# A change to a kernel

A Trainium2 kernel in raw Bass. Each change is traced through the code before it is run; then its result is given, and at the end why.

## The inputs

The reference program's inputs, by name, type and shape:

~~~text
x: float32 [10000, 512]
src: int32 [2500]
dst: int32 [2500]
edge_attr_64: float32 [2500, 64]
L0_gnn_W_conv: float32 [512, 128]
L0_gnn_b_conv: float32 [128]
L0_gnn_W_lin: float32 [128, 512]
L0_gnn_b_lin: float32 [512]
L1_gnn_W_self: float32 [3, 512, 512]
L1_gnn_W_neigh: float32 [3, 512, 512]
L1_gnn_b: float32 [3, 512]
L2_gnn_W1: float32 [1088, 512]
L2_gnn_b1: float32 [512]
L2_gnn_W2: float32 [512, 512]
L2_gnn_b2: float32 [512]
L2_gnn_W3: float32 [1024, 512]
L2_gnn_b3: float32 [512]
L2_gnn_W4: float32 [512, 512]
L2_gnn_b4: float32 [512]
L2_gnn_gamma: float32 [512]
L2_gnn_beta: float32 [512]
L3_gnn_W_l: float32 [512, 512]
L3_gnn_b_l: float32 [512]
L3_gnn_W_r: float32 [512, 512]
L3_gnn_gamma: float32 [512]
L3_gnn_beta: float32 [512]
~~~

## The kernel

This version passes the check below. Parts that the changes do not touch are left out, as marked.

~~~python
from contextlib import ExitStack
import concourse.bass as bass
from concourse import mybir
P = 128
F32 = mybir.dt.float32
F16 = mybir.dt.float16
BF16 = mybir.dt.bfloat16
I32 = mybir.dt.int32
ALU = mybir.AluOpType
ACT = mybir.ActivationFunctionType
AX = mybir.AxisListType
ADD, SUB, MUL, MAX, MIN, POW = ALU.add, ALU.subtract, ALU.mult, ALU.max, ALU.min, ALU.pow
N, D, E, ED, HID = 10000, 512, 2500, 64, 128
# ... lines 14 to 22 left out
FT = NT - ET
# ... lines 24 to 33 left out
LN_EPS, NORM_EPS, BN_EPS = 1e-5, 1e-12, 1e-5
# ... lines 35 to 41 left out
def wait_count(eng, sem, n):
    if not isinstance(n, int) or n > 0:
        eng.wait_ge(sem, n)
# ... lines 45 to 79 left out
def gnn_program(nc, x, src, dst, edge_attr, Wc, bc, Wlin, blin, Wself, Wneigh, bsage, W1, b1, W2, b2,
# ... lines 81 to 104 left out
    NU = len(units)
    def sb(ctx, name, shape, dt=F32):
        return ctx.enter_context(nc.sbuf_tensor(name, shape, dt))
    def ps(ctx, name, shape=(P, D)):
# ... lines 109 to 113 left out
    def sems(phase, names):
        return [sem(f"{phase}_{n}") for n in names.split()]
# ... lines 116 to 121 left out
    slots = sb(top, "slots", [P, NT * D])
    ident = sb(top, "ident", [P, P])
# ... lines 124 to 126 left out
        sb(top, n, [P, ET], I32) for n in ("src_i", "dst_i", "edge_i", "src_s", "dst_s", "vacated_i"))
    zone_slot, home, dis_dst, carry_c = (
        sb(top, n, [P, ET]) for n in ("zone_slot", "home", "dis_dst", "carry_c"))
# ... lines 130 to 133 left out
    minus_half = sb(top, "minus_half", [P, 1])
    minus_one = sb(top, "minus_one", [P, 1])
# ... lines 136 to 152 left out
    def product(pe, out_ap, hi, lo, w, n, nchunks=C, first=True, stop=True):
# ... lines 154 to 165 left out
    def prepare():
        with ExitStack() as ctx:
# ... lines 168 to 171 left out
            inv = sb(ctx, "w_inv", [P, NU], I32)
# ... lines 173 to 232 left out
            zid, made, s_max, s_maxT, s_diag, s_all, s_exp, s_up, s_hi, s_lo = sems(
# ... lines 234 to 236 left out
            (s_in, s_blank, s_cast, s_key, s_sign, s_zones, s_above, s_col, s_tri, s_ready, s_init, s_rec, s_recs, s_dcol,
             s_lineT, s_line, s_ends, s_lines, s_three, s_flag, s_mflag, s_order, s_morder, s_movers, s_ranks,
             s_mover_out, s_mover_in, s_home, s_node_out, s_degree, s_dis, s_link, s_base, s_selT, s_turn, s_sel, s_selout, s_vec, s_vecpart, s_vecout, s_bn,
             s_bnT) = sems(
# ... lines 241 to 248 left out
            def _(sp):
                sp.dma_start(col_i[0:EP, :], dst.rearrange("(p q) -> p q", q=EQ)).then_inc(s_in, 16)
                sp.dma_start(scol_i[0:EP, :], src.rearrange("(p q) -> p q", q=EQ)).then_inc(s_in, 16)
# ... lines 252 to 288 left out
            def _(pool):
# ... lines 290 to 299 left out
                nc.gpsimd.memset(ident[:, :], 0.0).then_inc(zid, 1)
# ... lines 301 to 332 left out
                nc.gpsimd.tensor_tensor(out=dis_dst[:, :], in0=degree[:, :], in1=half[:, :], op=POW).then_inc(s_dis, 1)
# ... lines 334 to 347 left out
            def _(act):
# ... lines 349 to 359 left out
                def turned_out(t):
                    act.wait_ge(s_turn, t + 1)
                    nc.scalar.activation(carry_c[:, t:t + 1], ps_sel[t % 2][:, SELW:SELW + 1], ACT.Copy)
                    nc.scalar.activation(sel[:, t * SELW:(t + 1) * SELW], ps_sel[t % 2][:, 0:SELW],
                                         ACT.Copy).then_inc(s_sel, 1)
# ... lines 365 to 385 left out
            def _(dve):
# ... lines 387 to 508 left out
                nc.vector.tensor_scalar(out=mx_diag[:, :], in0=ident[0:NU, 0:NU], scalar1=mx_col[:, 0:1], scalar2=None,
                                        op0=MUL).then_inc(s_diag, 1)
# ... lines 511 to 576 left out
            def _(pe):
# ... lines 578 to 584 left out
                nc.tensor.transpose(ps_line[0:ET, 0:P], dcol[:, :], ident[:, :]).then_inc(s_lineT, 1)
# ... lines 586 to 595 left out
                nc.tensor.transpose(ps_max[0:NU, 0:P], mx[:, :], ident[:, :]).then_inc(s_maxT, 1)
                pe.wait_ge(s_diag, 1)
                nc.tensor.matmul(ps_max[:, P:P + NU], ones[0:NU, :], mx_diag[:, :], start=True, stop=True).then_inc(s_all, 1)
                for t in range(ET):
# ... lines 600 to 604 left out
                    nc.tensor.matmul(ps_sel[t % 2][:, SELW:SELW + 1], selT[t % 2][:, SELW:SELW + P],
                                     ident[:, P - 1:P], start=True, stop=True).then_inc(s_turn, 1)
                pe.wait_ge(s_bn, 48)
                nc.tensor.transpose(ps_line[:, P:P + 3 * C], bn_rows[:, :], ident[0:3 * C, 0:3 * C]).then_inc(s_bnT, 1)
    class Norm:
        def __init__(self, ctx, name, n=4):
            self.n = n
            self.stats, self.mv, self.ve, self.rstd, self.shift, self.nm = (
                [sb(ctx, f"{name}_{part}{b}", [P, size]) for b in range(n)]
                for part, size in (("st", 6), ("mv", 2), ("ve", 1), ("rs", 1), ("sh", 1), ("nm", 1)))
            self.pause = sb(ctx, f"{name}_pause", [P, 1])
            self.s_stats, self.s_mv, self.s_ve, self.s_rstd, self.s_ready = sems(
                name, "stats mv ve rstd ready")
        def moments(self, dve, in_ap, v):
            nc.vector.bn_stats(self.stats[v.buf(self.n)][:, :], in_ap).then_inc(self.s_stats, 1)
        def aggregate(self, dve, v):
# ... lines 621 to 624 left out
            nc.vector.bn_aggr(self.mv[b][:, :], self.stats[b][:, :]).then_inc(self.s_mv, 1)
        def factors(self, pool, v, s_used):
            b = v.buf(self.n)
            pool.wait_ge(self.s_mv, v.t + 1)
            nc.gpsimd.tensor_tensor(out=self.nm[b][:, :], in0=self.mv[b][:, 0:1], in1=minus_one[:, :], op=MUL)
            nc.gpsimd.tensor_tensor(out=self.ve[b][:, :], in0=self.mv[b][:, 1:2], in1=eps_col[:, :],
                                    op=ADD).then_inc(self.s_ve, 1)
            pool.wait_ge(self.s_ve, v.t + 1)
            wait_count(pool, s_used, v.t + 1 - self.n)
            nc.gpsimd.tensor_tensor(out=self.rstd[b][:, :], in0=self.ve[b][:, :], in1=minus_half[:, :],
                                    op=POW).then_inc(self.s_rstd, 1)
            pool.wait_ge(self.s_rstd, v.t + 1)
            nc.gpsimd.tensor_tensor(out=self.shift[b][:, :], in0=self.nm[b][:, :], in1=self.rstd[b][:, :],
                                    op=MUL).then_inc(self.s_ready, 1)
        def apply(self, out_ap, in_ap, v, func=ACT.Relu):
            b = v.buf(self.n)
            return nc.scalar.activation(out_ap, in_ap, func, scale=self.rstd[b][:, 0:1],
                                        bias=self.shift[b][:, 0:1])
    class PairNorm:
        def __init__(self, ctx, name):
            self.stats, self.mv, self.nm, self.ve, self.rstd, self.shift = (
                [sb(ctx, f"{name}_{part}{b}", [P, 2] + size) for b in range(2)]
                for part, size in (("st", [6]), ("mv", [2]), ("nm", []), ("ve", []), ("rs", []), ("sh", [])))
            self.pause = sb(ctx, f"{name}_pause", [P, 1])
            self.s_stats, self.s_mv, self.s_ve, self.s_rstd, self.s_ready = sems(name, "stats mv ve rstd ready")
        def moments(self, dve, in_ap, g, k, done):
            b = g % 2
            nc.vector.bn_stats(self.stats[b][:, k, :], in_ap).then_inc(self.s_stats, 1)
            dve.wait_ge(self.s_stats, done)
# ... lines 654 to 670 stand in the diff
        def apply(self, out_ap, in_ap, g, k):
            b = g % 2
            return nc.scalar.activation(out_ap, in_ap, ACT.Relu, scale=self.rstd[b][:, k:k + 1],
                                        bias=self.shift[b][:, k:k + 1])
    def gcn_layer():
# ... lines 676 to 682 stand in the diff
        def end_pair(q):
            return [t for t in (2 * q, 2 * q + 1) if t < FT] if q < FP else [FT + 2 * (q - FP), FT + 2 * (q - FP) + 1]
        def rows_done(g, k=1):
            return min(2 * g + k + 1, NT)
        def end_done(q, k=1):
            return min(2 * q + k + 1, FT) if q < FP else 2 * q + k
        with ExitStack() as ctx:
            wc = sb(ctx, "q_wc", [P, C * HID])
            wl = sb(ctx, "q_wl", [HID, D])
# ... lines 692 to 711 stand in the diff
            ps_t = [ps(ctx, f"q_ps_t{k}") for k in range(2)]
            ps_w = [ps(ctx, f"q_ps_w{b}") for b in range(2)]
            ps_x = [ps(ctx, f"q_ps_x{k}") for k in range(2)]
            ps_h = [ps(ctx, f"q_ps_h{k}") for k in range(2)]
# ... lines 716 to 724 stand in the diff
            norm, norm1 = PairNorm(ctx, "q_norm"), PairNorm(ctx, "q_norm1")
            block = ctx.enter_context(nc.Block())
            STEPS = PAIRS_ALL + ZP + 5
            def of_rows(s, lag, stage):
                if 0 <= s - lag < PAIRS_ALL:
                    stage(s - lag)
            def of_end(s, lag, stage):
                if 0 <= s - ZP - lag < FP + ZP:
                    stage(s - ZP - lag)
            @block.sync
            def _(sp):
# ... lines 736 to 738 left out
                sp.dma_start(wl[:, :], Wlin[:, :]).then_inc(s_w, 16)
# ... lines 740 to 742 left out
                for k in range(3):
                    sp.dma_start(bias_l[k:k + 1, :], bias_part[k]).then_inc(s_bias, 16)
                def store_rows(g):
# ... lines 746 to 758 stand in the diff
                        sp.dma_start(slot_rows(x1_d, t), x1[t % 4][:, :]).then_inc(x_out[t % 4], 16)
                def load_sel(q):
                    if q >= FP:
                        for t in end_pair(q):
                            e = t - FT
                            wait_count(sp, s_conv, e - 3)
                            sp.dma_start(sl[e % 4][:, :], sel_d[:, e * SELW + GCN * P:e * SELW + (GCN + 1) * P]).then_inc(
# ... lines 766 to 782 stand in the diff
                    for k, t in enumerate(rows_pair(g)):
                        if g < ZP:
                            landed = zone_in[t - FT]
                        else:
# ... lines 787 to 789 left out
                            if t >= 8:
                                pool.wait_ge(norm.s_stats, rows_done(g - 4, k))
                        nc.gpsimd.indirect_dma_start(
# ... lines 793 to 801 stand in the diff
                        zone_slot[:, e:e + 1], None).then_inc(s_inv, 16)
                def home_slots(e):
                    nc.gpsimd.indirect_dma_start(
# ... lines 805 to 809 left out
                    nc.gpsimd.indirect_dma_start(
                        src_sf[:, e:e + 1], None, slot_d[:, :],
                        bass.IndirectOffsetOnAxis(ap=src_i[:, e:e + 1], axis=0)).then_inc(s_src, 16)
# ... lines 813 to 821 stand in the diff
                        bass.IndirectOffsetOnAxis(ap=src_s[:, e:e + 1], axis=0)).then_inc(m_in[b], 16)
                AHEAD = 4
                FIRST_SLOT, FIRST_SOURCE = ZP, ZP + 21
                for g in range(AHEAD):
                    gather(g)
                for s in range(STEPS):
                    if s + AHEAD < PAIRS_ALL:
                        gather(s + AHEAD)
                    of_rows(s, 0, factors)
                    of_end(s, FINISH, factors1)
# ... lines 832 to 841 left out
                    if s >= PAIRS_ALL + 2:
                        first = 2 * (s - PAIRS_ALL - 2) + (2 if s > PAIRS_ALL + 2 else 0)
                        for e in range(first, min(2 * (s - PAIRS_ALL - 2) + 4, ET)):
                            gather_edges(e)
            @block.vector
            def _(dve):
                def bias():
                    dve.wait_ge(s_brow, 1)
                    nc.vector.tensor_tensor(out=bias_row, in0=ps_x[0][0:1, :], in1=bias_row, op=ADD).then_inc(s_bpart, 1)
# ... lines 851 to 864 left out
                def moments(g, k):
                    tiles = rows_pair(g)
                    if k < len(tiles):
                        t = tiles[k]
                        if g < ZP:
                            dve.wait_ge(zone_in[t - FT], 16)
# ... lines 871 to 876 stand in the diff
                    dve.wait_ge(s_rowsT, rows_done(g))
# ... lines 878 to 889 stand in the diff
                        e = end_pair(q)[k] - FT
                        b = e % 4
                        dve.wait_ge(m_in[b], 16 * (e // 4 + 1))
                        if e:
                            dve.wait_ge(s_carry, e)
# ... lines 895 to 906 stand in the diff
                        b = t % 4
                        dve.wait_ge(s_mm, end_done(q, k))
                        wait_count(dve, x_out[b], 16 * (t // 4))
                        wait_count(dve, s_h1, t - 3)
                        nc.vector.tensor_tensor(out=x1[b][:, :], in0=ps_x[t % 2][:, :], in1=slot(t), op=ADD).then_inc(
# ... lines 912 to 933 stand in the diff
                        bias()
            @block.scalar
            def _(act):
                def normed(g, k):
                    if k < len(rows_pair(g)):
                        act.wait_ge(norm.s_ready, g + 1)
                        wait_count(act, s_turn, rows_done(g - 1, k) if g else 0)
                        norm.apply(h[k][:, :], slot(rows_pair(g)[k]), g, k).then_inc(s_h, 1)
                def turned(g, k):
                    if k < len(rows_pair(g)):
                        act.wait_ge(s_turn, rows_done(g, k))
                        wait_count(act, s_proj, g)
                        part = hT[:, :].rearrange("p (c n) -> p c n", c=C)[:, :, k * P:(k + 1) * P]
                        nc.scalar.activation(part, ps_t[k][:, :].rearrange("p (c n) -> p c n", c=C), ACT.Copy).then_inc(
                            s_hT, 1)
# ... lines 949 to 963 stand in the diff
                        t = end_pair(q)[k]
                        act.wait_ge(norm1.s_ready, q + 1)
                        wait_count(act, s_turn1, t - 1)
                        norm1.apply(h1[t % 2][:, :], x1[t % 4][:, :], q, k).then_inc(s_h1, 1)
                def hi(q):
                    for t in end_pair(q):
                        act.wait_ge(s_turn1, t + 1)
                        nc.scalar.activation(slot_hi(t), ps_h[t % 2][:, :], ACT.Copy, scale=SCALE_LN).then_inc(s_hi, 1)
                for s in range(STEPS):
# ... lines 973 to 975 left out
                    of_end(s, FINISH, lambda q: convolved(q, 0))
                    of_rows(s, 1, lambda g: turned(g, 0))
                    of_rows(s, 1, lambda g: turned(g, 1))
                    of_end(s, FINISH + 1, lambda q: normed1(q, 0))
                    of_end(s, FINISH, lambda q: convolved(q, 1))
                    of_end(s, FINISH + 1, lambda q: normed1(q, 1))
                    of_end(s, FINISH + 1, hi)
            @block.tensor
            def _(pe):
                def bias():
                    pe.wait_ge(s_w, 64)
                    nc.tensor.matmul(ps_x[0][0:1, :], bias_c[:, :], wl[:, :], start=True, stop=True).then_inc(s_brow, 1)
                def nodes():
                    pe.wait_ge(s_node_l, 16)
                    nc.tensor.transpose(ps_h[0][:, 0:FT], node_l[0:FT, :], ident[0:FT, 0:FT]).then_inc(s_nodeT, 1)
                def turn(g, k):
                    if k < len(rows_pair(g)):
                        pe.wait_ge(s_h, rows_done(g, k))
                        wait_count(pe, s_hT, rows_done(g - 1, k) if g else 0)
                        transposes(pe, ps_t[k], h[k]).then_inc(s_turn, 1)
                def project(g):
                    n = len(rows_pair(g))
                    pe.wait_ge(s_hT, rows_done(g))
                    wait_count(pe, s_rows, g - 1)
                    wait_count(pe, s_cT, g - 1)
                    for c in range(C):
                        ins = nc.tensor.matmul(ps_w[g % 2][:, 0:n * P], wc[:, c * HID:(c + 1) * HID],
                                               hT[:, c * 2 * P:c * 2 * P + n * P], start=c == 0, stop=c == C - 1)
                    ins.then_inc(s_proj, 1)
# ... lines 1005 to 1011 stand in the diff
                        e = end_pair(q)[k] - FT
                        if e == 0:
                            pe.wait_ge(s_hT, NT)
                        pe.wait_ge(s_carried, e + 1)
                        nc.tensor.matmul(ps_k[0:1, 0:HID], carry_c[:, e:e + 1], m[e % 4][:, :], start=True,
                                         stop=True).then_inc(s_carry, 1)
                def convolve(q, k):
# ... lines 1019 to 1030 stand in the diff
                    if k < len(end_pair(q)):
                        t = end_pair(q)[k]
                        if t == 0:
                            pe.wait_ge(s_bias, 48)
                        wait_count(pe, s_x1, t - 1)
                        nc.tensor.matmul(ps_x[t % 2][:, :], ones3[:, :], bias_l[:, :], start=True, stop=False)
                        if q < FP:
# ... lines 1038 to 1044 stand in the diff
                        t = end_pair(q)[k]
                        pe.wait_ge(s_h1, t + 1)
                        wait_count(pe, s_lo, t - 1)
                        transposes(pe, ps_h[t % 2], h1[t % 2]).then_inc(s_turn1, 1)
                nodes()
# ... lines 1050 to 1066 stand in the diff
            self.nm = nm
            self.m = [sb(ctx, f"{phase}_m{b}", [P, D]) for b in range(nm)]
            self.sl = [sb(ctx, f"{phase}_sel{b}", [P, P]) for b in range(2)]
            self.s_carry, self.s_carried, self.s_sum, self.s_hi, self.s_lo = sems(
                phase, "carry carried sum ahi alo")
            self.m_in, self.sel_in = pair(phase, "min", nm), pair(phase, "selin")
            self.norm = Norm(ctx, f"{phase}_en", 2) if normed else None
# ... lines 1074 to 1079 left out
        def gather(self, pool, e):
            b = e.buf(self.nm)
            wait_count(pool, self.s_sum, e.t + 1 - self.nm)
# ... lines 1083 to 1085 left out
        def moments(self, dve, e):
            b = e.buf(self.nm)
            dve.wait_ge(self.m_in[b], 16 * (e.uses(self.nm) + 1))
            self.norm.moments(dve, self.m[b][:, :], e)
            self.norm.aggregate(dve, e)
        def normed_rows(self, act, e):
            b = e.buf(self.nm)
            act.wait_ge(self.norm.s_ready, e.t + 1)
            self.norm.apply(self.m[b][:, :], self.m[b][:, :], e).then_inc(self.s_row, 1)
        def carry(self, dve, e):
            b = e.buf(self.nm)
            if self.norm:
                dve.wait_ge(self.s_row, e.t + 1)
            else:
                dve.wait_ge(self.m_in[b], 16 * (e.uses(self.nm) + 1))
            if e.t:
                dve.wait_ge(self.s_carry, e.t)
                nc.vector.tensor_copy(self.m[b][0:1, :], self.ps_c[0:1, :]).then_inc(self.s_carried, 1)
            else:
                nc.vector.memset(self.m[b][0:1, :], 0.0).then_inc(self.s_carried, 1)
# ... lines 1106 to 1122 left out
        def lo(self, dve, e):
# ... lines 1124 to 1127 left out
    def sage_layer(l):
# ... lines 1129 to 1133 left out
        with ExitStack() as ctx:
# ... lines 1135 to 1154 left out
            s_w, s_wn, s_f, s_mm, s_r, s_en, s_em, s_rn, s_h, s_turn, s_hi, s_lo, s_x2, s_h3 = sems(
# ... lines 1156 to 1158 left out
            norm = Norm(ctx, f"{phase}_norm") if final else None
# ... lines 1160 to 1164 left out
            s_slot, s_slot_i = sems(phase, "slot sloti")
# ... lines 1166 to 1225 left out
            def _(pool):
                def factor(v):
                    b = v.buf(2)
                    pool.wait_ge(s_em, v.t + 1)
                    wait_count(pool, s_h, v.t - 1)
                    nc.gpsimd.tensor_tensor(out=rn[b][:, :], in0=em[b][:, :], in1=minus_half[:, :],
                                            op=POW).then_inc(s_rn, 1)
# ... lines 1233 to 1251 left out
            def _(dve):
# ... lines 1253 to 1256 left out
                def z_sum(v):
                    b = v.buf(ng)
                    dve.wait_ge(s_mm, v.t + 1)
# ... lines 1260 to 1278 left out
                def lo(v):
# ... lines 1280 to 1287 left out
                def residual(v):
                    b = v.buf(4)
                    dve.wait_ge(s_h, v.t + 1)
# ... lines 1291 to 1305 left out
            def _(act):
# ... lines 1307 to 1310 left out
                def hi_rows(v):
                    b = v.buf(4)
                    act.wait_ge(s_h, v.t + 1)
                    wait_count(act, turn_out[b], 16 * v.uses(4))
                    nc.scalar.activation(halves16[b][:, 0:D], g[b][:, :], ACT.Copy, scale=scale_out).then_inc(s_hi, 1)
                def normed(v):
                    b = v.buf(nh)
                    act.wait_ge(norm.s_ready, v.t + 1)
                    wait_count(act, s_turn, v.t + 1 - nh)
                    wait_count(act, h_out[b], 16 * v.uses(nh))
                    norm.apply(h3[b][:, :], x1[v.buf(4)][:, :], v).then_inc(s_h3, 1)
                def unit_rows(v):
                    b = v.buf(ng)
                    act.wait_ge(s_rn, v.t + 1)
                    nc.scalar.activation(g[b][:, :], g[b][:, :], ACT.Relu,
                                         scale=rn[v.buf(2)][:, 0:1]).then_inc(s_h, 1)
# ... lines 1327 to 1333 left out
            def _(pe):
                pe.wait_ge(s_w, 32)
                def project(v):
# ... lines 1337 to 1348 left out
                    ins.then_inc(s_mm, 1)
# ... lines 1350 to 1355 left out
    class Mish:
        def __init__(self, ctx, name):
            self.c = [sb(ctx, f"{name}_c{b}", [P, D]) for b in range(2)]
            self.e = sb(ctx, f"{name}_e", [P, D])
            self.s_c, self.s_e, self.s_w, self.s_l, self.s_q, self.s_rw, self.s_u = sems(
# ... lines 1361 to 1392 left out
    def edge_hidden():
        with ExitStack() as ctx:
# ... lines 1395 to 1407 left out
            s_w, s_f, s_wc, s_et, s_eT, s_mm, s_r, s_mt, s_mT = sems("e", "w f wc et eT mm r mt mT")
# ... lines 1409 to 1439 left out
            def _(dve):
# ... lines 1441 to 1453 left out
                def attributes(v):
                    dve.wait_ge(s_et, v.t + 1)
                    wait_count(dve, s_mm, v.t)
                    nc.vector.tensor_copy(eaT[:, :], ps_e[0:ED, 0:P]).then_inc(s_eT, 1)
                def z_sum(v):
                    dve.wait_ge(s_mm, v.t + 1)
# ... lines 1460 to 1468 left out
            def _(act):
                def hi(v):
                    for s in range(2):
                        act.wait_ge(s_turn[s], v.t + 1)
                        wait_count(act, s_mm, v.t - 1)
                        nc.scalar.activation(hT[s][v.buf(2)][:, 0:D], ps_t[s][:, :], ACT.Copy, scale=SCALE_LN)\
                            .then_inc(s_hi[s], 1)
                def copy_m(v):
                    act.wait_ge(s_mt, v.t + 1)
                    wait_count(act, s_out, 16 * v.t)
                    nc.scalar.activation(mT[:, :], ps_m[:, :], ACT.Copy).then_inc(s_mT, 1)
# ... lines 1480 to 1482 left out
            def _(pe):
# ... lines 1484 to 1495 left out
                def hidden(v):
# ... lines 1497 to 1502 left out
                    product(pe, ps_1[b][:, :], lambda c: hT[c // C][b][:, (c % C) * P:(c % C + 1) * P],
                            lambda c: hT[c // C][b][:, D + (c % C) * P:D + (c % C + 1) * P], w1, D,
                            nchunks=2 * C, first=False).then_inc(s_mm, 1)
# ... lines 1506 to 1510 left out
    def edge_messages():
        with ExitStack() as ctx:
# ... lines 1513 to 1525 left out
            s_w, s_f, s_mm, s_r, s_carry, s_carried, s_sum, s_aT, s_mm3, s_tot = sems(
# ... lines 1527 to 1532 left out
            def _(sp):
# ... lines 1534 to 1538 left out
                def load(v):
                    b = v.buf(2)
                    wait_count(sp, s_mm, v.t - 1)
                    sp.dma_start(mT[b][:, :], hid_d[:, bass.ds(v.t * D, D)]).then_inc(m_in[b], 16)
                def load_sel(v):
# ... lines 1544 to 1557 left out
            def _(dve):
# ... lines 1559 to 1562 left out
                def z_sum(v):
                    dve.wait_ge(s_mm, v.t + 1)
# ... lines 1565 to 1570 left out
                def carry(v):
                    dve.wait_ge(mish.s_u, v.t + 1)
                    if isinstance(v.t, int) and v.t == 0:
                        nc.vector.memset(mish.c[v.buf(2)][0:1, :], 0.0).then_inc(s_carried, 1)
                        return
                    dve.wait_ge(s_carry, v.t)
                    nc.vector.tensor_copy(mish.c[v.buf(2)][0:1, :], ps_c[0:1, :]).then_inc(s_carried, 1)
# ... lines 1578 to 1586 left out
            def _(act):
                def copy_sums(v):
# ... lines 1589 to 1591 left out
                    nc.scalar.activation(aT[b][:, :], ps_a[b][:, :], ACT.Copy).then_inc(s_aT, 1)
# ... lines 1593 to 1595 left out
            def _(pe):
                pe.wait_ge(s_w, 48)
                def message(v):
# ... lines 1599 to 1604 left out
                    ins.then_inc(s_mm, 1)
# ... lines 1606 to 1647 left out
    def node_update():
        with ExitStack() as ctx:
# ... lines 1650 to 1665 left out
            (s_w, s_f, s_w4, s_ones, s_mm, s_added, s_s, s_l, s_th, s_u, s_mm4, s_yn, s_xb, s_ry, s_x3, s_h4,
             s_turn, s_hi, s_lo) = sems(
# ... lines 1668 to 1719 left out
            def _(pool):
# ... lines 1721 to 1727 left out
                def y_factor(v):
                    b = v.buf(2)
                    pool.wait_ge(normy.s_mv, v.t + 1)
                    nc.gpsimd.tensor_tensor(out=normy.ve[b][:, :], in0=normy.mv[b][:, 1:2], in1=eps_col[:, :],
                                            op=ADD).then_inc(normy.s_ve, 1)
                    pool.wait_ge(normy.s_ve, v.t + 1)
                    wait_count(pool, s_x3, v.t - 1)
                    nc.gpsimd.tensor_tensor(out=normy.rstd[b][:, :], in0=normy.ve[b][:, :], in1=minus_half[:, :],
                                            op=POW).then_inc(s_ry, 1)
# ... lines 1737 to 1746 left out
            def _(dve):
# ... lines 1748 to 1756 left out
                def add_messages(k):
                    def stage(v):
                        if in_zone(v):
                            e = v.t - FT
                            dve.wait_ge(zg_in[e % 2], 16 * (e // 2 + 1))
                            dve.wait_ge(s_mm, mish_count(v, k))
# ... lines 1763 to 1775 left out
                def y_stats(v):
# ... lines 1777 to 1782 left out
                    nc.vector.bn_aggr(normy.mv[b][:, :], normy.stats[b][:, :]).then_inc(normy.s_mv, 1)
                def residual(v):
                    b = v.buf(4)
                    dve.wait_ge(normy.s_mv, v.t + 1)
# ... lines 1787 to 1797 left out
                def lo(v):
# ... lines 1799 to 1813 left out
            def _(act):
# ... lines 1815 to 1825 left out
                def z_there(v, k):
                    act.wait_ge(s_mm, mish_count(v, k))
# ... lines 1828 to 1856 left out
            def _(pe):
                pe.wait_ge(s_ones, 1)
                pe.wait_ge(s_w, 96)
                def update(v, tiles):
# ... lines 1861 to 1863 left out
                    for c in range(C):
# ... lines 1865 to 1872 left out
                        if c % 2:
                            ins.then_inc(s_mm, 1)
# ... lines 1875 to 1902 left out
    def batch_rows(zx, stats):
        phase = "z"
        with ExitStack() as ctx:
# ... lines 1906 to 1911 left out
            s_w, s_wn, s_f, s_mm, s_z, s_st = sems(phase, "w wn f mm z st")
# ... lines 1913 to 1955 left out
            def _(act):
                act.wait_ge(s_f, 1)
                for g in range(GROUPS):
                    n = len(tiles_of(g)) * P
                    for c in range(C):
# ... lines 1961 to 1963 left out
                        act.wait_ge(s_mm, C * g + c + 1)
# ... lines 1965 to 1970 left out
            def _(pe):
# ... lines 1972 to 1979 left out
                for g in range(GROUPS):
                    tiles = tiles_of(g)
# ... lines 1982 to 1984 left out
                    for c in range(C):
# ... lines 1986 to 1997 left out
                        ins.then_inc(s_mm, 1)
# ... lines 1999 to 2004 left out
    def finish(zx, stats):
        with ExitStack() as ctx:
            a_col, b_col, ve, rstd = (sb(ctx, f"f_{n}", [P, C]) for n in ("a", "b", "ve", "rstd"))
            gam, bet = bn_cols[:, C:2 * C], bn_cols[:, 2 * C:3 * C]
            half = sb(ctx, "f_half", [P, C])
            mv = sb(ctx, "f_mv", [P, C, 2])
# ... lines 2011 to 2013 left out
            s_half, s_mv, s_ve, s_rstd, s_coef, s_a, s_turn, s_o = sems("f", "half mv ve rstd coef a turn o")
# ... lines 2015 to 2023 left out
            def _(pool):
                nc.gpsimd.memset(half[:, :], -0.5).then_inc(s_half, 1)
                pool.wait_ge(s_half, 1)
                pool.wait_ge(s_ve, 1)
                nc.gpsimd.tensor_tensor(out=rstd[:, :], in0=ve[:, :], in1=half[:, :], op=POW).then_inc(s_rstd, 1)
# ... lines 2029 to 2117 left out
~~~

## The check

Each version is built for the chip and then run in the instruction-level simulator with its race detector on. The run must end, and the outputs must be finite and agree with the reference within bounds. A version can fail by a data race, a semaphore race, a deadlock, NaN or inf, wrong values, a read of memory that it has not written, or a refusal by the build. The simulator fills memory that was never written with NaN and refuses most reads of bytes that still belong to an earlier tile.

## Change 1, to the kernel above

~~~diff
--- before.py
+++ after.py
@@ -654,17 +654,18 @@
             wait_count(dve, self.s_ready, g - 1)
             nc.vector.memset(self.pause[:, :], 0.0)
             nc.vector.bn_aggr(self.mv[b][:, k, :], self.stats[b][:, k, :]).then_inc(self.s_mv, 1)
-        def factors(self, pool, g, n, done, s_used, used, consts):
+        def above_eps(self, dve, g, n, done):
             b = g % 2
-            minus_one2, eps2, minus_half2 = (c[:, 0:n] for c in consts)
-            pool.wait_ge(self.s_mv, done)
-            nc.gpsimd.tensor_tensor(out=self.nm[b][:, 0:n], in0=self.mv[b][:, 0:n, 0], in1=minus_one2, op=MUL)
-            nc.gpsimd.tensor_tensor(out=self.ve[b][:, 0:n], in0=self.mv[b][:, 0:n, 1], in1=eps2, op=ADD).then_inc(
-                self.s_ve, 1)
+            dve.wait_ge(self.s_mv, done)
+            nc.vector.tensor_scalar(out=self.ve[b][:, 0:n], in0=self.mv[b][:, 0:n, 1], scalar1=LN_EPS, scalar2=None,
+                                    op0=ADD).then_inc(self.s_ve, 1)
+        def factors(self, pool, g, n, s_used, used, minus_one2, minus_half2):
+            b = g % 2
             pool.wait_ge(self.s_ve, g + 1)
+            nc.gpsimd.tensor_tensor(out=self.nm[b][:, 0:n], in0=self.mv[b][:, 0:n, 0], in1=minus_one2[:, 0:n], op=MUL)
             wait_count(pool, s_used, used)
-            nc.gpsimd.tensor_tensor(out=self.rstd[b][:, 0:n], in0=self.ve[b][:, 0:n], in1=minus_half2, op=POW).then_inc(
-                self.s_rstd, 1)
+            nc.gpsimd.tensor_tensor(out=self.rstd[b][:, 0:n], in0=self.ve[b][:, 0:n], in1=minus_half2[:, 0:n],
+                                    op=POW).then_inc(self.s_rstd, 1)
             pool.wait_ge(self.s_rstd, g + 1)
             nc.gpsimd.tensor_tensor(out=self.shift[b][:, 0:n], in0=self.nm[b][:, 0:n], in1=self.rstd[b][:, 0:n],
                                     op=MUL).then_inc(self.s_ready, 1)
@@ -676,7 +677,7 @@
         ZP = ET // 2
         FP = (FT + 1) // 2
         PAIRS_ALL = ZP + FP
-        FINISH = 3
+        FINISH = 4
         assert ET % 2 == 0 and FT % 2 == 1
         def rows_pair(g):
             return [FT + 2 * g, FT + 2 * g + 1] if g < ZP else [t for t in (2 * (g - ZP), 2 * (g - ZP) + 1) if t < FT]
@@ -692,20 +693,19 @@
             bias_c = sb(ctx, "q_bias_c", [HID, 1])
             bias_l = sb(ctx, "q_bias_l", [3, D], BF16)
             ones3 = sb(ctx, "q_ones3", [3, P], BF16)
-            consts = [sb(ctx, f"q_{n}", [P, 2]) for n in ("minus_one", "eps", "minus_half")]
+            minus_one2, minus_half2 = sb(ctx, "q_minus_one", [P, 2]), sb(ctx, "q_minus_half", [P, 2])
             node_l = sb(ctx, "q_node_l", [P, P])
             beyond = sb(ctx, "q_beyond", [P, 1])
             src_sf = sb(ctx, "q_src_sf", [P, ET])
             h = [sb(ctx, f"q_h{k}", [P, D]) for k in range(2)]
             hT = sb(ctx, "q_hT", [P, C * 2 * P])
-            cT = [sb(ctx, f"q_cT{b}", [HID, 2 * P]) for b in range(3)]
+            cT = [sb(ctx, f"q_cT{b}", [HID, 2 * P]) for b in range(4)]
             hw = [sb(ctx, f"q_hw{b}", [P, 2 * HID]) for b in range(2)]
             hwz = sb(ctx, "q_hwz", [P, ET * HID])
             x1 = [sb(ctx, f"q_x1{b}", [P, D]) for b in range(4)]
             h1 = [sb(ctx, f"q_h1{k}", [P, D]) for k in range(2)]
             m = [sb(ctx, f"q_m{b}", [P, HID]) for b in range(4)]
             sl = [sb(ctx, f"q_sel{b}", [P, P]) for b in range(4)]
-            diag = [sb(ctx, f"q_diag{b}", [P, P]) for b in range(2)]
             bias_row = x1[0][0:1, :]
             bias_part = [x1[1][0:1, 0:D // 2].bitcast(BF16), x1[1][0:1, D // 2:D].bitcast(BF16),
                          x1[2][0:1, 0:D // 2].bitcast(BF16)]
@@ -716,9 +716,9 @@
             ps_k = ps_t[0]
             (s_const, s_beyond, s_w, s_brow, s_bpart, s_bias, s_node_l, s_nodeT, s_nodes, s_h, s_turn, s_hT, s_proj, s_cT,
              s_rowsT, s_rows, s_hwz, s_mm, s_x1, s_h1, s_turn1, s_hi, s_lo, s_inv, s_src, s_src_s, s_carried, s_carry,
-             s_diag, s_conv, s_cZ) = sems(
+             s_conv, s_cZ) = sems(
                 "q", "const beyond w brow bpart bias nodel nodeT nodes h turn hT proj cT rowsT rows hwz mm x1 h1 turn1 hi "
-                "lo inv src srcs carried carry diag conv cZ")
+                "lo inv src srcs carried carry conv cZ")
             zone_in = [sem(f"q_zin{e}") for e in range(ET)]
             x_in, x_out, hw_out = pair("q", "xin", 8), pair("q", "xout", 4), pair("q", "hwout")
             m_in, sel_in = pair("q", "min", 4), pair("q", "selin", 4)
@@ -746,13 +746,8 @@
                     tiles = rows_pair(g)
                     sp.wait_ge(s_rows, g + 1)
                     rows = hw_d[tiles[0] * P:(tiles[-1] + 1) * P, :].rearrange("(k p) f -> p k f", p=P)
-                    if g < ZP:
-                        sp.dma_start(rows, hwz[:, 2 * g * HID:(2 * g + 2) * HID].rearrange("p (k f) -> p k f", f=HID))\
-                            .then_inc(s_hwz, 16)
-                    else:
-                        n = len(tiles)
-                        sp.dma_start(rows, hw[g % 2][:, 0:n * HID].rearrange("p (k f) -> p k f", f=HID)).then_inc(
-                            hw_out[g % 2], 16)
+                    sp.dma_start(rows, hw[g % 2][:, 0:len(tiles) * HID].rearrange("p (k f) -> p k f", f=HID)).then_inc(
+                        hw_out[g % 2], 16)
                 def store_x(q):
                     for k, t in enumerate(end_pair(q)):
                         sp.wait_ge(s_x1, end_done(q, k))
@@ -766,17 +761,17 @@
                                 sel_in[e % 4], 16)
                 for s in range(STEPS):
                     of_rows(s, 2, store_rows)
-                    of_end(s, FINISH - 1, load_sel)
+                    of_end(s, FINISH - 2, load_sel)
                     of_end(s, FINISH, store_x)
                 for b in range(4):
                     sp.wait_ge(x_out[b], 16 * ((NT + 3 - b) // 4))
             @block.gpsimd
             def _(pool):
-                for tile, value in zip(consts, (-1.0, LN_EPS, -0.5)):
-                    nc.gpsimd.memset(tile[:, :], value).then_inc(s_const, 1)
                 nc.gpsimd.memset(ones3[:, :], 1.0).then_inc(s_const, 1)
+                nc.gpsimd.memset(minus_one2[:, :], -1.0).then_inc(s_const, 1)
+                nc.gpsimd.memset(minus_half2[:, :], -0.5).then_inc(s_const, 1)
                 nc.gpsimd.memset(beyond[:, :], float(NOWHERE)).then_inc(s_const, 1)
-                pool.wait_ge(s_const, 5)
+                pool.wait_ge(s_const, 4)
                 nc.gpsimd.affine_select(out=beyond[:, :], in_=beyond[:, :], compare_op=ALU.is_ge, fill=0.0,
                                         base=-HEAD, pattern=[[0, 1]], channel_multiplier=1).then_inc(s_beyond, 1)
                 def gather(g):
@@ -793,9 +788,9 @@
                             slot(t), None, x[:, :],
                             bass.IndirectOffsetOnAxis(ap=node_i[:, t:t + 1], axis=0)).then_inc(landed, 16)
                 def factors(g):
-                    norm.factors(pool, g, len(rows_pair(g)), rows_done(g), s_h, rows_done(g - 2) if g > 1 else 0, consts)
+                    norm.factors(pool, g, len(rows_pair(g)), s_h, rows_done(g - 2) if g > 1 else 0, minus_one2, minus_half2)
                 def factors1(q):
-                    norm1.factors(pool, q, len(end_pair(q)), end_done(q), s_h1, end_done(q - 2) if q > 1 else 0, consts)
+                    norm1.factors(pool, q, len(end_pair(q)), s_h1, end_done(q - 2) if q > 1 else 0, minus_one2, minus_half2)
                 def zone_slots(e):
                     nc.gpsimd.indirect_dma_start(
                         slot_d[:, :], bass.IndirectOffsetOnAxis(ap=node_i[:, FT + e:FT + e + 1], axis=0),
@@ -813,9 +808,8 @@
                 def gather_edges(e):
                     b = e % 4
                     if e == 0:
-                        pool.wait_ge(s_hwz, 16 * ZP)
                         for k in range(2):
-                            pool.wait_ge(hw_out[k], 16 * FP // 2)
+                            pool.wait_ge(hw_out[k], 16 * PAIRS_ALL // 2)
                     wait_count(pool, s_conv, e - 3)
                     nc.gpsimd.indirect_dma_start(
                         m[b][:, :], None, hw_d[:, :],
@@ -871,6 +865,8 @@
                         else:
                             dve.wait_ge(x_in[t % 8], 16 * (t // 8 + 1))
                         norm.moments(dve, slot(t), g, k, rows_done(g, k))
+                        if k == len(tiles) - 1:
+                            norm.above_eps(dve, g, len(tiles), rows_done(g))
                 def rows_out(g):
                     tiles = rows_pair(g)
                     n = len(tiles)
@@ -878,12 +874,19 @@
                     if g < ZP:
                         for k in range(2):
                             e = 2 * g + k
+                            if k == 0:
+                                wait_count(dve, hw_out[g % 2], 16 * (g // 2))
                             ins = nc.vector.tensor_scalar(
-                                out=hwz[:, e * HID:(e + 1) * HID], in0=ps_w[g % 2][:, (2 + k) * P:(3 + k) * P],
+                                out=hw[g % 2][:, k * HID:(k + 1) * HID], in0=ps_w[g % 2][:, (2 + k) * P:(3 + k) * P],
                                 scalar1=dis_dst[:, e:e + 1], scalar2=None, op0=MUL)
                         ins.then_inc(s_rows, 1)
+                        dve.wait_ge(s_rows, g + 1)
+                        for k in range(2):
+                            e = 2 * g + k
+                            nc.vector.tensor_scalar(out=hwz[:, e * HID:(e + 1) * HID], in0=hw[g % 2][:, k * HID:(k + 1) * HID],
+                                                    scalar1=dis_dst[:, e:e + 1], scalar2=None, op0=MUL).then_inc(s_hwz, 1)
                     else:
-                        wait_count(dve, hw_out[g % 2], 16 * ((g - ZP) // 2))
+                        wait_count(dve, hw_out[g % 2], 16 * (g // 2))
                         nc.vector.tensor_copy(hw[g % 2][:, 0:n * HID], ps_w[g % 2][:, 2 * P:(2 + n) * P]).then_inc(s_rows, 1)
                 def carry(q, k):
                     if q >= FP:
@@ -895,12 +898,6 @@
                             nc.vector.tensor_copy(m[b][0:1, :], ps_k[0:1, 0:HID]).then_inc(s_carried, 1)
                         else:
                             nc.vector.memset(m[b][0:1, :], 0.0).then_inc(s_carried, 1)
-                def diagonal(q, k):
-                    if q >= FP:
-                        e = end_pair(q)[k] - FT
-                        wait_count(dve, s_conv, e - 1)
-                        nc.vector.tensor_scalar(out=diag[e % 2][:, :], in0=ident[:, :], scalar1=dis_dst[:, e:e + 1],
-                                                scalar2=None, op0=MUL).then_inc(s_diag, 1)
                 def residual(q, k):
                     if k < len(end_pair(q)):
                         t = end_pair(q)[k]
@@ -912,22 +909,22 @@
                             s_x1, 1)
                         dve.wait_ge(s_x1, t + 1)
                         norm1.moments(dve, x1[b][:, :], q, k, end_done(q, k))
+                        if k == len(end_pair(q)) - 1:
+                            norm1.above_eps(dve, q, k + 1, end_done(q))
                 def lo(q):
                     for t in end_pair(q):
                         dve.wait_ge(s_hi, t + 1)
                         nc.vector.scalar_tensor_tensor(out=slot_lo(t), in0=ps_h[t % 2][:, :], scalar=SCALE_LN,
                                                        in1=slot_hi(t), op0=MUL, op1=SUB).then_inc(s_lo, 1)
                 for s in range(STEPS):
-                    of_end(s, FINISH, lambda q: carry(q, 0))
-                    of_end(s, FINISH, lambda q: diagonal(q, 0))
-                    of_end(s, FINISH, lambda q: carry(q, 1))
                     of_end(s, FINISH + 2, lo)
                     of_rows(s, 0, lambda g: moments(g, 0))
                     of_rows(s, 2, rows_out)
                     of_rows(s, 0, lambda g: moments(g, 1))
-                    of_end(s, FINISH, lambda q: diagonal(q, 1))
                     of_end(s, FINISH, lambda q: residual(q, 0))
+                    of_end(s, FINISH - 1, lambda q: carry(q, 0))
                     of_end(s, FINISH, lambda q: residual(q, 1))
+                    of_end(s, FINISH - 1, lambda q: carry(q, 1))
                     if s == 0:
                         nodes()
                     if s == 1:
@@ -949,15 +946,15 @@
                 def projected(g):
                     n = len(rows_pair(g))
                     act.wait_ge(s_proj, g + 1)
-                    wait_count(act, s_rowsT, rows_done(g - 3) if g > 2 else 0)
-                    wait_count(act, s_mm, end_done(g - 3 - ZP) if g - 3 - ZP >= 0 else 0)
-                    nc.scalar.activation(cT[g % 3][:, 0:n * P], ps_w[g % 2][:, 0:n * P], ACT.Copy).then_inc(s_cT, 1)
+                    wait_count(act, s_rowsT, rows_done(g - 4) if g > 3 else 0)
+                    wait_count(act, s_mm, end_done(g - 4 - ZP) if g - 4 - ZP >= 0 else 0)
+                    nc.scalar.activation(cT[g % 4][:, 0:n * P], ps_w[g % 2][:, 0:n * P], ACT.Copy).then_inc(s_cT, 1)
                 def convolved(q, k):
                     if q >= FP:
                         t = end_pair(q)[k]
                         act.wait_ge(s_conv, t - FT + 1)
-                        wait_count(act, s_mm, end_done(q - 3))
-                        nc.scalar.activation(cT[(q + ZP) % 3][:, k * P:(k + 1) * P], ps_w[k][:, 0:P],
+                        wait_count(act, s_mm, end_done(q - 4))
+                        nc.scalar.activation(cT[(q + ZP) % 4][:, k * P:(k + 1) * P], ps_w[k][:, 0:P],
                                              ACT.Copy).then_inc(s_cZ, 1)
                 def normed1(q, k):
                     if k < len(end_pair(q)):
@@ -1005,7 +1002,7 @@
                 def rows(g):
                     pe.wait_ge(s_cT, g + 1)
                     for k in range(len(rows_pair(g))):
-                        nc.tensor.transpose(ps_w[g % 2][:, (2 + k) * P:(3 + k) * P], cT[g % 3][:, k * P:(k + 1) * P],
+                        nc.tensor.transpose(ps_w[g % 2][:, (2 + k) * P:(3 + k) * P], cT[g % 4][:, k * P:(k + 1) * P],
                                             ident[:, :]).then_inc(s_rowsT, 1)
                 def carry(q, k):
                     if q >= FP:
@@ -1019,12 +1016,12 @@
                     if q >= FP:
                         e = end_pair(q)[k] - FT
                         out_ap = ps_w[k][:, 0:P]
-                        if e < 4:
+                        if e < 2:
                             pe.wait_ge(s_rows, PAIRS_ALL)
                             pe.wait_ge(s_cT, PAIRS_ALL)
                         wait_count(pe, s_cZ, e - 1)
-                        pe.wait_ge(s_diag, e + 1)
-                        nc.tensor.matmul(out_ap, hwz[:, e * HID:(e + 1) * HID], diag[e % 2][:, :], start=True, stop=False)
+                        pe.wait_ge(s_hwz, e + 1)
+                        nc.tensor.matmul(out_ap, hwz[:, e * HID:(e + 1) * HID], ident[:, :], start=True, stop=False)
                         pe.wait_ge(sel_in[e % 4], 16 * (e // 4 + 1))
                         nc.tensor.matmul(out_ap, m[e % 4][:, :], sl[e % 4][:, :], start=False, stop=True).then_inc(s_conv, 1)
                 def linear(q, k):
@@ -1038,7 +1035,7 @@
                             pe.wait_ge(s_cT, q + ZP + 1)
                         else:
                             pe.wait_ge(s_cZ, t - FT + 1)
-                        nc.tensor.matmul(ps_x[t % 2][:, :], cT[(q + ZP) % 3][:, k * P:(k + 1) * P], wl[:, :], start=False,
+                        nc.tensor.matmul(ps_x[t % 2][:, :], cT[(q + ZP) % 4][:, k * P:(k + 1) * P], wl[:, :], start=False,
                                          stop=True).then_inc(s_mm, 1)
                 def turn1(q, k):
                     if k < len(end_pair(q)):
@@ -1050,17 +1047,17 @@
                 bias()
                 for s in range(STEPS):
                     of_rows(s, 2, project)
-                    of_end(s, FINISH, lambda q: carry(q, 0))
                     of_rows(s, 1, lambda g: turn(g, 0))
                     of_end(s, FINISH, lambda q: convolve(q, 0))
                     of_rows(s, 1, lambda g: turn(g, 1))
-                    of_end(s, FINISH, lambda q: carry(q, 1))
                     of_rows(s, 2, rows)
                     of_end(s, FINISH, lambda q: convolve(q, 1))
                     of_end(s, FINISH, lambda q: linear(q, 0))
                     of_end(s, FINISH + 1, lambda q: turn1(q, 0))
                     of_end(s, FINISH, lambda q: linear(q, 1))
+                    of_end(s, FINISH - 1, lambda q: carry(q, 0))
                     of_end(s, FINISH + 1, lambda q: turn1(q, 1))
+                    of_end(s, FINISH - 1, lambda q: carry(q, 1))
     class EdgeSums:
         def __init__(self, ctx, phase, source, kind, scale, nm, aT, ps_a, ps_c, normed=False):
             self.source, self.kind, self.scale, self.aT, self.ps_a, self.ps_c = source, kind, scale, aT, ps_a, ps_c
~~~

### Trace

1. Hunks in order.
   - `PairNorm`: the eps add moves from GpSimd to VectorE (`above_eps`), and `factors` waits on `s_ve`, no longer on `s_mv`.
   - `FINISH` goes from 3 to 4.
   - `consts` becomes `minus_one2` and `minus_half2`; `cT` goes from 3 to 4 buffers; `diag` and `s_diag` are removed.
   - `store_rows`: zone rows now leave through `hw` and `hw_out`, not `hwz`.
   - `load_sel` moves to lag `FINISH - 2`; the memsets on `s_const` go from 5 to 4.
   - `gather_edges` waits for `hw_out` at `16 * PAIRS_ALL // 2`.
   - `rows_out` writes `hw`, then `hwz` with a second factor, with `s_hwz` counted by VectorE.
   - `carry` moves to lag `FINISH - 1` on VectorE and TensorE; `convolve` uses `ident`; the `cT` waits use distance 4.
   - The `STEPS` line is in no hunk.

2. Sizes. E = 2500 gives ET = 20, so ZP = 10. N = 10000 needs 79 tiles; with NT = 79, FT = 59 (odd, as asserted), FP = 30 and PAIRS_ALL = 40. The old wait `16 * FP // 2` = 240 matches 15 stores per parity. The new one is 320, which matches 20 stores per parity, zone pairs included.

3. `above_eps`. Can `ve[b]` be overwritten while GpSimd still reads it? Before each `bn_aggr`, VectorE waits `s_ready` >= g - 1, so the shift of pair g-2 has completed, and the POW before it too. The write then waits `s_mv` >= `rows_done(g)`. For g = 39, `len(tiles)` is 1 and the call falls in k = 0 with count 79. For norm1, q = 29 gives 59 and q = 30 gives 61, both equal to the aggregates issued. There is one `s_ve` per pair. GpSimd reads `mv` after `s_ve` >= g + 1, which follows the `s_mv` wait. Closed.

4. Constants. Four memsets increment `s_const` and `pool.wait_ge(s_const, 4)` matches. `minus_one2` and `minus_half2` are filled before any factor. In the `sems` call both the variable list and the string lose exactly `diag`. In space, `cT` adds 1 KiB per partition and `diag` frees 1 KiB. Closed.

5. Zone rows. At g = 2, `wait_count(dve, hw_out[0], 16)` covers store 0 before `hw[0]` is rewritten; at g = 10 the count is 80 = 16 * 5, for stores 0, 2, 4, 6, 8. `dve.wait_ge(s_rows, g + 1)` orders the write of `hw` before the VectorE read into `hwz`; the Trainium skill says such a same-engine read needs a semaphore, and it is there. Arithmetic: `hwz` = rows * dis * dis, times `ident`, equals the old (rows * dis) through diag(dis). `s_hwz` ends at 20, and `convolve` asks for e + 1. Closed.

6. `cT` with four buffers. `projected(g)` writes `cT[g % 4]` after `rows_done(g - 4)` transposes and `end_done(g - 4 - ZP)` products. `convolved(q)` waits `end_done(q - 4)`, the product that last read `cT[(q + ZP) % 4]`. For g = 14 this is linear(0) at step 14, while projected(14) is at step 16. No cycle and no overlap. In `convolve`, e = 0 and e = 1 take `ps_w[0]` and `ps_w[1]` after `s_rows` and `s_cT` reach 40; e = 2 waits `s_cZ` >= 1. `e < 2` suffices.

7. Can the earlier carry deadlock? GpSimd step 42 gathers e = 0..3. VectorE carry(30) is at step 43 and TensorE carry(30) at the end of step 43, before convolve(30) at step 44. GpSimd step 43 gathers e = 4, 5, waiting `s_conv` 1 and 2, which step 44 of TensorE supplies. What precedes that on TensorE is linear(29) and turn1(28), whose factors were issued at GpSimd steps up to 42. In step 44, VectorE does residual(30,0), carry(31,0), residual(30,1), carry(31,1), and TensorE does linear 0, linear 1, carry 0, carry 1. carry(31,1) waits `s_carry` 3, given by carry(31,0). No cycle.

8. `load_sel(q)` is at SP step q + 12. For q = 32 (e = 4, 5) it waits `s_conv` 1 and 2 at step 44, where convolve(30) runs with `sl` loaded at step 42. The residuals there need stores of pair 28 only, issued at SP step 42. Closed.

9. Does every stage still reach its last pair with `FINISH` = 4? `of_end` runs stage(s - ZP - lag) while that is below FP + ZP = 40, so pair 39 runs at s = 49 + lag. `STEPS = PAIRS_ALL + ZP + 5` = 55, so the last s is 54.
   - residual, linear, store_x, factors1: lag 4, s = 53, reached.
   - turn1, normed1, hi: lag 5, s = 54, reached.
   - `of_end(s, FINISH + 2, lo)`: lag 6, s = 55, not reached. Before, lag 5 gave 54, an exact fit.

   So lo(39), tiles 77 and 78, is never issued.

10. Does that hang? turn1 for t = 78 waits `s_lo` >= 77. lo(38) runs at step 54 and covers tiles 75 and 76, so `s_lo` reaches 77. The printed waits are all met; the block ends.

11. What stands in `slot_lo(77)` and `slot_lo(78)`? The definitions of `slot_hi` and `slot_lo` are left out. `slots` has D fp32 words per tile, so two 16-bit halves of D elements fill exactly one slot. `hi` overwrites one half; the other keeps bits of the fp32 rows of `x` that `gather` put there. These are written bytes, so the unwritten-read check has nothing to find. Read as 16-bit floats, the low halves of fp32 mantissas are close to random: exponent all ones in about 1 of 32 for fp16, or 1 of 256 for bf16. Over 128 partitions and 256 words per tile that is at least about a hundred NaN or inf values per tile. The next layer's matmuls use hi and lo (`product(pe, out_ap, hi, lo, ...)`), so these are read as matmul operands for the rows of two zone tiles. Its loads are left out, but all 79 tiles hold graph nodes.

12. Weighing. Steps 3 to 8 show no race, deadlock or build refusal. The one fault is certain on every schedule: the low half of the last pair is never written, because `STEPS` did not grow with `FINISH`. Stale fp32 bits read as 16-bit floats should yield NaN or inf first; merely wrong finite values would need benign low bits. The forecast is NaN or inf.

Verdict before the run: it produces NaN or inf (chance of passing: 3 in 100).

### Result

The version produced NaN or inf.

~~~text
NonfiniteError: slots has 271 nan elements, 1.654052734375%
~~~

## Trying a fix

Steps 9 and 11 hold the fault. The message names `slots`: 271 is 1.654 % of 16384 elements, 128 by 128. Stale fp32 read as fp16 predicts about 256, one in 32 of the 8192 low halves. `STEPS` must reach 56 so that `lo(39)` runs.

~~~diff
--- before.py
+++ after.py
@@ -725,5 +725,5 @@
             norm, norm1 = PairNorm(ctx, "q_norm"), PairNorm(ctx, "q_norm1")
             block = ctx.enter_context(nc.Block())
-            STEPS = PAIRS_ALL + ZP + 5
+            STEPS = PAIRS_ALL + ZP + FINISH + 2
             def of_rows(s, lag, stage):
                 if 0 <= s - lag < PAIRS_ALL:
~~~

The added step is s = 55, where only `lo(39)` of the printed `of_end` stages is active; its waits for `s_hi` 78 and 79 are met by `hi(39)` at s = 54. `gather_edges` gets an empty range there. No buffer or semaphore is added. The left-out GpSimd steps are likely bounded already, since s = 54 was past their work. What remains is a race that the NaN may have hidden; the printed waits show none. Chance of passing: 90 in 100.

The patched version passed the check.

The pass confirms that the added step is enough; the patched version was not run on a chip. The patch cures the fault: `lo(39)` now runs, and the change keeps all its parts. The reading as fp16 rested on left-out lines, and so did the bound on the left-out GpSimd steps at s = 55.

## Why change 1 failed

The rule is the code's own loop arithmetic: a stage of lag L reaches pair 39 only if `STEPS` is at least 50 + L. Before the change the longest lag was 5 and `STEPS` was 55, so `lo(39)` fell on the last step. A chip would be harmed too, because the instructions are absent from the program (not run).

The trace in hindsight. Step 9 decided it. Step 8 has one false statement: the residuals of pair 30 "need stores of pair 28 only". Tile 59 waits for the store of tile 55, in pair 27, and tile 60 for that of tile 56, in pair 28; the latest is still pair 28, so the step's close holds. Step 11 rested on left-out definitions of `slot_lo` and `slot_hi` and on the 16-bit format; the message, naming NaN in `slots`, supports it. The patched version shows no other failure of the change under this check, which bears out the outcome of steps 3 to 8 there.

To carry over. When a change raises the lag of a software pipeline, recompute the last step of its longest lag against the loop bound; if only the final stage falls off and no later wait needs its count, nothing hangs and stale bytes remain.
